# A change to a kernel

A Trainium2 kernel in raw Bass. Each change is traced through the code before it is run; then its result is given, and at the end why.

## The inputs

From the reference program:

~~~python
kernel_name = 'mk_seq_preln_d1_jaxref_r8_d16aee'
_drawn_inputs = setup_inputs
def setup_inputs(seed: int=0):
    np.random.seed(seed)
    _w = jnp.asarray
    def _L0_attn_setup():
        import jax, jax.numpy as jnp
        import numpy as np
        LN_EPS = 1e-05
        def _phi(x):
            return jax.nn.elu(x) + 1.0
        key = jax.random.key(seed)
        ks = jax.random.split(key, 5)
        B, N, D = (4, 1024, 128)
        s = 1.0 / np.sqrt(D)
        return {'H': jax.random.normal(ks[0], (B, N, D), dtype=jnp.float32), 'W_qkv': jax.random.normal(ks[1], (3 * D, D), dtype=jnp.float32) * s, 'b_qkv': jax.random.normal(ks[2], (3 * D,), dtype=jnp.float32) * 0.01, 'W_proj': jax.random.normal(ks[3], (D, D), dtype=jnp.float32) * s, 'b_proj': jax.random.normal(ks[4], (D,), dtype=jnp.float32) * 0.01, 'gamma': jnp.ones((D,), dtype=jnp.float32), 'beta': jnp.zeros((D,), dtype=jnp.float32)}
    _L0_attn_in = _L0_attn_setup()
    def _L0_ffn_setup():
        import jax, jax.numpy as jnp
        import numpy as np
        D_MODEL = 128
        HIDDEN = 512
        N_EXPERTS = 8
        TOP_K = 2
        key = jax.random.key(seed)
        k_x, k_r, k_w1, k_w2 = jax.random.split(key, 4)
        x = jax.random.normal(k_x, (2, 128, D_MODEL), dtype=jnp.float32)
        Wr = jax.random.normal(k_r, (D_MODEL, N_EXPERTS), dtype=jnp.float32) * 0.02
        W1 = jax.random.normal(k_w1, (N_EXPERTS, D_MODEL, HIDDEN), dtype=jnp.float32) * 0.02
        W2 = jax.random.normal(k_w2, (N_EXPERTS, HIDDEN, D_MODEL), dtype=jnp.float32) * 0.02
        return {'x': x, 'Wr': Wr, 'W1': W1, 'W2': W2}
    _L0_ffn_in = _L0_ffn_setup()
    _d = {'L0_attn_H': _L0_attn_in['H'], 'L0_attn_W_qkv': _L0_attn_in['W_qkv'], 'L0_attn_b_qkv': _L0_attn_in['b_qkv'], 'L0_attn_W_proj': _L0_attn_in['W_proj'], 'L0_attn_b_proj': _L0_attn_in['b_proj'], 'L0_attn_gamma': _L0_attn_in['gamma'], 'L0_attn_beta': _L0_attn_in['beta'], 'L0_ffn_Wr': _L0_ffn_in['Wr'], 'L0_ffn_W1': _L0_ffn_in['W1'], 'L0_ffn_W2': _L0_ffn_in['W2']}
    _x0 = _d['L0_attn_H']
    _d['L0_attn_H'] = jax.random.normal(jax.random.fold_in(jax.random.key(seed), 1), (16, 256, 128), dtype=_x0.dtype)
    del _x0
    return _d
def setup_inputs(seed=0):
    import zlib
    import numpy as np
    out = dict(_drawn_inputs(seed))
    spreads = {'L0_attn_gamma': (1.0, 0.2), 'L0_attn_beta': (0.0, 0.1)}
    factors = {'L0_ffn_Wr': 4.756, 'L0_ffn_W1': 4.547, 'L0_ffn_W2': 4.492}
    for name, (base, spread) in spreads.items():
        noise = np.random.default_rng([zlib.crc32(name.encode()), seed]).standard_normal(out[name].shape)
        drawn = base * np.exp(spread * noise) if base else spread * noise
        out[name] = jnp.asarray(drawn.astype(out[name].dtype))
    for name, factor in factors.items():
        out[name] = (out[name] * factor).astype(out[name].dtype)
    return out
~~~

## The kernel

This version passes the check below. Parts that the changes do not touch are left out, as marked.

~~~python
from contextlib import ExitStack
import concourse.bass as bass
from concourse import mybir
ALU = mybir.AluOpType
ACT = mybir.ActivationFunctionType
AX = mybir.AxisListType
F32 = mybir.dt.float32
F16 = mybir.dt.float16
BF16 = mybir.dt.bfloat16
I32 = mybir.dt.int32
P = 128
LN_EPS = 1e-5
DEN_MIN = 1e-6
NEG_HUGE = -3.0e38
class Item:
    def __init__(self, unroll, j, c, j_min=0):
        self.unroll, self.j, self.c = unroll, j, c
        self.n = unroll * j + c
        self.least = unroll * (j if isinstance(j, int) else j_min) + c
    def slot(self, k):
        return self.c % k
    def round(self):
        return self.j + self.c // self.unroll
    def least_round(self):
        return self.least // self.unroll
def build(nc, x, wqkv_t, b_all, wproj_t, gamma, beta, w_router, w1, w2, out):
    D = wproj_t.shape[0]
    TOK = x.shape[0] * x.shape[1] * x.shape[2] // D
    E = w_router.shape[1]
    HID = w1.shape[1] // E
    HEADS = 16
    HD = D // HEADS
    CH = HID // P
    TB = 2
    SEQ = TB * P
    NB = TOK // SEQ
    VW = D + HEADS
    UB = 4
    PT = 2 * TB
    REGION = TOK + P
    ROW = D + 4
    MEAN, RSTD, GATE, TOKEN = D, D + 1, D + 2, D + 3
    NT = TOK // P + E - 1
    UT = 6
    LAG_B, LAG_T = 8, 5
    assert D == P and NB % UB == 0 and HID % P == 0
    R = SEQ // HEADS
    assert R == HEADS == 16
    rows_dram = nc.dram_tensor("expert_rows", [E * REGION, ROW], F32, kind="Internal").ap()
    with ExitStack() as ctx:
        def sb(name, shape, dt=F32):
            return ctx.enter_context(nc.sbuf_tensor(name, shape, dt))
        def ps(name, shape):
            return ctx.enter_context(nc.psum_tensor(name, shape, F32))
        def sem(name):
            return ctx.enter_context(nc.semaphore(name))
# ... lines 57 to 75 left out
        before = sb("before", [P, P], F16)
# ... lines 77 to 90 left out
        moments = sb("moments", [P, 2, 3, TB, 2])
# ... lines 92 to 98 left out
        exp_k = sb("exp_k", [P, 2, TB, D])
        phi_q = sb("phi_q", [P, 2, SEQ])
        phi_k = sb("phi_k", [P, 2, TB, D])
        v_sb = sb("v_sb", [P, 2, TB, VW])
        kv_sb = sb("kv_sb", [P, 2, VW])
# ... lines 104 to 117 left out
        chosen = sb("chosen", [P, PT, E], F16)
# ... lines 119 to 126 left out
        pos_sel = sb("pos_sel", [P, PT, E])
# ... lines 128 to 153 left out
        sum_ps = bank[2][:, 0:VW]
        q_ps = bank[3][:, 0:SEQ]
        kv_ps = bank[4][:, :].rearrange("p (t c) -> p t c", t=TB)
        num_ps = bank[5][:, 0:TB * VW].rearrange("p (t c) -> p t c", t=TB)
        proj_ps = [bank[6 + h][:, :].rearrange("p (t k c) -> p t k c", t=TB, k=2) for h in range(2)]
        logit_ps = bank[2][:, 256:256 + PT * E].rearrange("p (t e) -> p t e", t=PT)
        rank_ps = bank[2][:, 320:320 + PT * E].rearrange("p (t e) -> p t e", t=PT)
        count_ps = bank[2][:, 384:384 + E]
        wr_mean_ps = bank[7][:, 0:E]
# ... lines 163 to 165 left out
        S = {n: sem(n) for n in (
# ... lines 167 to 169 left out
            "stats1_done", "moments1_done", "moments3_done", "eps_added", "rstd_done", "nb1_done",
            "xn_done", "xx_done", "resid_done", "xnT_in_ps", "xnT_done", "q_in_ps", "kv_in_ps",
            "expk_done", "v_done", "expq_done", "phik_done", "phiq_done", "sum_in_ps",
            "kvsum_done", "num_in_ps", "den_done", "rden_done", "attn_done", "regrouped_done",
            "attnT_in_ps", "attnT_done", "proj_in_ps", "moments2_done", "x1_done", "x1T_in_ps",
            "x1T_done", "stats3_done", "row_tail_done",
            "logits_in_ps", "logits_read", "top1_done", "is_top_done", "key_done",
            "top_key_done", "chosen_done", "rest_done", "top2_done", "diff_done", "gap_done",
            "exp_gap_done", "gate_den_done", "n_chosen_done", "ranks_in_ps", "pos_sel_done",
            "seen_done", "pos_done", "counts_in_ps", "table_step", "table_done",
            "got_n_done", "got_in_ps", "got_T_done", "w1_tile_done", "hid_in_ps", "hid_done",
# ... lines 181 to 185 left out
        X_CHUNKS = [(0, 1), (1, 2), (2, 4), (4, NB)]
        def pass_1(eng, step):
            def peeled(s):
                def at(lag):
                    return Item(UB, (s - lag) // UB, (s - lag) % UB) if 0 <= s - lag < NB else None
                step(s, at)
            first = 2 * UB
            for s in range(first):
                peeled(s)
            with eng.Fori(first // UB, NB // UB) as j:
                for u in range(UB):
                    step(u, lambda lag: Item(UB, j, u - lag, first // UB))
            for s in range(NB, NB + LAG_B):
                peeled(s)
        def pass_2(eng, step):
            def peeled(s):
                def at(lag):
                    return Item(UT, (s - lag) // UT, (s - lag) % UT) if 0 <= s - lag < NT else None
                step(at)
# ... lines 205 to 212 left out
        def pair(b):
            return UB // 2 * b.j + b.c // 2
        def span(b1, b5, b6):
            there = [k for k, b in enumerate((b1, b5, b6)) if b is not None]
            return (there[0], there[-1] + 1) if there else (0, 0)
        def u_count(b1, b5, b6):
            return next(b.n + lag for b, lag in ((b1, 1), (b5, 5), (b6, 6)) if b is not None)
        def x_tile(b, t):
            return x_sb[:, bass.ds(b.n, 1), t * D:t * D + D].rearrange("p a d -> p (a d)")
        block = ctx.enter_context(nc.Block())
        @block.sync
        def _(sp):
            def load_x(c):
                lo, hi = X_CHUNKS[c]
                sp.dma_start(x_sb[:, lo:hi, :], x[:, lo:hi, :]).then_inc(x_in[c], 16)
            load_x(0)
            sp.dma_start(wqkv[:, :], wqkv_t).then_inc(S["weights_in"], 16)
            load_x(1)
            load_x(2)
# ... lines 232 to 239 left out
            def step(at):
                t = at(0)
                if t is not None:
                    row = sp.value_load(tile_row[0:1, bass.ds(t.n, 1)], min_val=0, max_val=E * REGION - P)
                    if t.least >= UT:
                        sp.wait_ge(S["done_ready"], t.n - UT + 1)
                    sp.dma_start(got[:, t.slot(UT), :], rows_dram[bass.ds(row, P), :])\
                      .then_inc(got_in[t.slot(UT)], 16)
# ... lines 248 to 251 left out
        def _(pool):
# ... lines 253 to 274 left out
            def more_constants():
# ... lines 276 to 282 left out
                g.iota(first_key[:, :, :], pattern=[[0, PT], [-1, E]], base=E, channel_multiplier=0,
                       allow_small_or_imprecise_dtypes=True)
                g.iota(seen[:, :], pattern=[[REGION // P, E]], base=1, channel_multiplier=0,
                       allow_small_or_imprecise_dtypes=True)
                g.iota(token_no[:, :].rearrange("p (b t) -> p b t", t=TB), pattern=[[SEQ, NB], [1, TB]],
                       base=0, channel_multiplier=TB)
                g.iota(region_base[:, :], pattern=[[REGION, E]], base=P, channel_multiplier=0,
                       allow_small_or_imprecise_dtypes=True)
                g.iota(step_128[:, :, :], pattern=[[0, E], [P, TOK // P]], base=0, channel_multiplier=0,
                       allow_small_or_imprecise_dtypes=True)
                g.iota(tile_no[:, :], pattern=[[1, NT]], base=0, channel_multiplier=0,
                       allow_small_or_imprecise_dtypes=True)
                g.iota(tile_end[:, :], pattern=[[P, NT]], base=P, channel_multiplier=0,
                       allow_small_or_imprecise_dtypes=True).then_inc(S["pool_const"], 1)
            def write_padding(h):
                each = E // UB
                g.dma_start(rows_dram.rearrange("(e r) c -> r e c", e=E)[0:P, each * h:each * (h + 1)],
                            pad_rows[:, :].unsqueeze(1).to_broadcast([P, each, ROW]))\
                 .then_inc(rows_free[h], 16)
            def scatter(b, last, tile):
                g.indirect_dma_start(
                    out=rows_dram, in_=rows[:, (b.c - (not last)) % UB, tile, :],
                    out_offset=bass.IndirectOffsetOnAxis(
                        ap=pos[:, (b.c // 2) % 2, TB * last + tile:TB * last + tile + 1], axis=0),
                    in_offset=None, bounds_check=E * REGION - 1, oob_is_err=False)\
                 .then_inc(rows_free[(b.c - (not last)) % UB], 16)
            def step(u, at):
                b1, b2, b5, b6, b7, b8 = at(1), at(2), at(5), at(6), at(7), at(8)
                lo, hi = span(b1, b5, b6)
                if lo < hi:
                    pool.wait_ge(S["eps_added"], u_count(b1, b5, b6))
                    w = moments[:, u % 2, lo:hi, :, 1]
                    g.tensor_tensor(w, w, neg_half[:, lo:hi, :], ALU.pow).then_inc(S["rstd_done"], 1)
                if b1 is not None and b1.least < UB:
                    write_padding(b1.least)
                if b1 is not None and b1.least == UB:
                    more_constants()
                if b6 is not None:
                    if b6.least == 0:
                        pool.wait_ge(S["pool_const"], 5)
                    g.tensor_copy(rows[:, b6.slot(UB), :, TOKEN].bitcast(I32),
# ... lines 324 to 328 left out
                going = next(((b, last) for b, last in ((b7, 0), (b8, 1))
                              if b is not None and b.c % 2 == 1), None)
                if going:
                    if not going[1]:
# ... lines 333 to 337 left out
                if b2 is not None:
                    h = b2.slot(2)
                    if b2.least == 0:
                        pool.wait_ge(S["affine_in"], 32)
                    pool.wait_ge(S["xx_done"], b2.n + 1)
# ... lines 343 to 346 left out
            def step(at):
                t = at(5)
                if t is not None:
                    pool.wait_ge(S["done_ready"], t.n + 1)
                    pool.sem_inc(S["passed_gate"], 1)
                    g.indirect_dma_start(
                        out=out, out_offset=bass.IndirectOffsetOnAxis(
                            ap=done_token[:, t.slot(UT):t.slot(UT) + 1], axis=0),
                        in_=done[:, t.slot(UT), :], in_offset=None, bounds_check=TOK - 1, oob_is_err=False).then_inc(out_done[t.slot(UT)], 16)
            pass_2(pool, step)
        @block.tensor
        def _(pe):
            t_ = nc.tensor
            pe.wait_ge(S["pool_const"], 2)
            def step(u, at):
                b1, b2, b3, b4, b5, b6 = at(1), at(2), at(3), at(4), at(5), at(6)
                closes = b6 is not None and b6.c % 2 == 1
                n = pair(b6) if closes else None
                if b3 is not None:
                    h = b3.slot(2)
                    pe.wait_ge(S["phik_done"], b3.n + 1)
                    pe.wait_ge(S["v_done"], b3.n + 1)
                    if closes:
                        pe.wait_ge(S["logits_read"], n + 1)
                    for t in range(TB):
                        mm = t_.matmul(sum_ps, phi_k[:, h, t, :], v_sb[:, h, t, :],
                                       start=t == 0, stop=t == TB - 1)
                    mm.then_inc(S["sum_in_ps"], 1)
                if b2 is not None:
                    h = b2.slot(2)
                    if b2.least == 0:
                        pe.wait_ge(S["weights_in"], 16)
                        pe.wait_ge(S["dve_const"], 2)
                    pe.wait_ge(S["xnT_done"], b2.n + 1)
                    for t in range(TB):
                        t_.matmul(kv_ps[:, t, :], ones_b[:, 0:P], bias3[:, D:3 * D], start=True, stop=False)
                        mm = t_.matmul(kv_ps[:, t, :], xnT[:, h, P * t:P * t + P], wqkv[:, D:3 * D],
                                       start=False, stop=True)
                    mm.then_inc(S["kv_in_ps"], 1)
                if b4 is not None:
                    h = b4.slot(2)
                    pe.wait_ge(S["regrouped_done"], b4.n + 1)
                    for t in range(TB):
                        mm = t_.transpose(attnT_ps[:, P * t:P * t + P],
                                          regrouped[:, h, t, :, :].rearrange("p d r -> p (d r)"), ident[:, :])
                    mm.then_inc(S["attnT_in_ps"], 1)
                if b2 is not None:
                    h = b2.slot(2)
                    if b2.least >= 1:
                        pe.wait_ge(S["phiq_done"], b2.n)
                    t_.matmul(q_ps, bias3[:, 0:D], ones_b[:, :], start=True, stop=False)
                    t_.matmul(q_ps, wqkv[:, 0:D], xnT[:, h, :], start=False, stop=True)\
                      .then_inc(S["q_in_ps"], 1)
                if b3 is not None:
                    h = b3.slot(2)
                    pe.wait_ge(S["kvsum_done"], b3.n + 1)
                    pe.wait_ge(S["phiq_done"], b3.n + 1)
                    for t in range(TB):
                        mm = t_.matmul(num_ps[:, t, :], phi_q[:, h, P * t:P * t + P], kv_sb[:, h, :],
                                       start=True, stop=True)
                    mm.then_inc(S["num_in_ps"], 1)
                if b5 is not None:
                    pe.wait_ge(S["x1_done"], b5.n + 1)
                    if b4 is not None:
                        pe.wait_ge(S["attnT_done"], b4.n + 1)
                    for t in range(TB):
                        mm = t_.transpose(x1T_ps[:, P * t:P * t + P], rows[:, b5.slot(UB), t, 0:D], ident[:, :])
                    mm.then_inc(S["x1T_in_ps"], 1)
                if closes:
                    if b6.least == 1:
                        pe.wait_ge(S["pool_const"], 5)
                    pe.wait_ge(S["chosen_done"], n + 1)
                    if b6.least >= 2:
                        pe.wait_ge(S["seen_done"], n)
                    t_.matmul(rank_ps, ones_h[:, :], seen[:, :].unsqueeze(1).to_broadcast([P, PT, E]),
                              start=True, stop=False)
                    for t in range(PT - 1):
                        t_.matmul(rank_ps[:, t + 1:PT, :], ones_h[:, :],
                                  chosen[:, t:t + 1, :].to_broadcast([P, PT - 1 - t, E]),
                                  start=False, stop=False)
                    t_.matmul(rank_ps, before[:, :], chosen[:, :, :], start=False, stop=True)\
                      .then_inc(S["ranks_in_ps"], 1)
                if b4 is not None:
                    h = b4.slot(2)
                    pe.wait_ge(S["attnT_done"], b4.n + 1)
                    if b4.least == 0:
                        pe.wait_ge(S["proj_const"], 2)
                        pe.wait_ge(S["router_const"], 1)
                    for t in range(TB):
                        t_.matmul(proj_ps[h][:, t, :, :], ones_b[:, 0:P], bias3[:, 3 * D:5 * D],
                                  start=True, stop=False)
                        mm = t_.matmul(proj_ps[h][:, t, :, :], attnT[:, h, P * t:P * t + P], wproj2[:, :, :],
                                       start=False, stop=True)
                    mm.then_inc(S["proj_in_ps"], 1)
                if b5 is not None:
                    h = b5.slot(2)
                    pe.wait_ge(S["x1T_done"], b5.n + 1)
                    if closes:
                        pe.wait_ge(S["pos_sel_done"], n + 1)
                    for t in range(TB):
                        mm = t_.matmul(logit_ps[:, TB * h + t, :], x1T[:, h, P * t:P * t + P], wr_c[:, :],
                                       start=True, stop=True)
                    mm.then_inc(S["logits_in_ps"], 1)
                if b1 is not None:
                    h = b1.slot(2)
                    pe.wait_ge(S["xn_done"], b1.n + 1)
                    for t in range(TB):
                        mm = t_.transpose(xnT_ps[:, P * t:P * t + P], xn[:, h, t, :], ident[:, :])
                    mm.then_inc(S["xnT_in_ps"], 1)
                    if b1.least == 0:
                        pe.wait_ge(S["weights_in"], 48)
                        t_.matmul(wr_mean_ps, averaging[:, :], wr[:, :], start=True, stop=True)\
                          .then_inc(S["router_mean_in_ps"], 1)
            pass_1(pe, step)
            pe.wait_ge(S["seen_done"], NB // 2)
            pe.wait_ge(S["pos_sel_done"], NB // 2)
            t_.matmul(count_ps, ones_h[:, :], seen[:, :], start=True, stop=True).then_inc(S["counts_in_ps"], 1)
            pe.wait_ge(S["ffn_in"], 32)
            pe.wait_ge(S["table_done"], 1)
            def step(at):
                t3, t4, t5 = at(3), at(4), at(5)
                if t3 is not None:
                    h = t3.slot(2)
                    pe.wait_ge(S["got_n_done"], t3.n + 1)
                    t_.transpose(got_ps[h], got_n[:, h, :], ident[:, :]).then_inc(S["got_in_ps"], 1)
                if t4 is not None:
                    h = t4.slot(2)
                    pe.wait_ge(S["got_T_done"], t4.n + 1)
                    pe.wait_ge(S["w1_tile_done"], t4.n + 1)
                    for c in range(CH):
                        mm = t_.matmul(hid_ps[h][:, c, :], w1_tile[:, h, P * c:P * c + P], got_T[:, h, :],
                                       start=True, stop=True)
                    mm.then_inc(S["hid_in_ps"], 1)
                if t5 is not None:
                    h = t5.slot(2)
                    expert = pe.value_load(tile_expert[0:1, bass.ds(t5.n, 1)], min_val=0, max_val=E - 1)
                    pe.wait_ge(S["hid_done"], t5.n + 1)
                    if t5.least >= 2:
                        pe.wait_ge(S["done_ready"], t5.n - 1)
                    for c in range(CH):
                        mm = t_.matmul(y_ps[h], hid[:, h, c, :], w2_sb[:, bass.ds(expert * HID + P * c, P)],
                                       start=c == 0, stop=c == CH - 1)
                    mm.then_inc(S["y_in_ps"], 1)
            pass_2(pe, step)
        @block.scalar
        def _(act):
            a = nc.scalar
            act.dma_start(bias_f[0:65, 0:4 * D], b_all.partition_broadcast(65)).then_inc(S["bias_in"], 16)
            act.dma_start(gamma_b[:, :], gamma.partition_broadcast(P)).then_inc(S["affine_in"], 16)
            act.dma_start(beta_b[:, :], beta.partition_broadcast(P)).then_inc(S["affine_in"], 16)
            def step(u, at):
                b1, b2, b4, b5, b6 = at(1), at(2), at(4), at(5), at(6)
                if b2 is not None:
                    h = b2.slot(2)
                    for t in range(TB):
                        i = a.activation(xx[:, h, t, :], x_tile(b2, t), ACT.Identity,
                                         bias=nb1[:, h, t:t + 1], scale=rp1[:, h, t:t + 1])
                    i.then_inc(S["xx_done"], 1)
                if b2 is not None:
                    h = b2.slot(2)
                    act.wait_ge(S["kv_in_ps"], b2.n + 1)
                    a.copy(v_sb[:, h, :, 0:D], kv_ps[:, :, D:2 * D]).then_inc(S["v_done"], 1)
                if b4 is not None:
                    act.wait_ge(S["attnT_in_ps"], b4.n + 1)
                    a.copy(attnT[:, b4.slot(2), :], attnT_ps).then_inc(S["attnT_done"], 1)
                if b2 is not None:
                    h = b2.slot(2)
                    a.activation(exp_k[:, h, :, :], kv_ps[:, :, 0:D], ACT.Exp, bias=-1.0).then_inc(S["expk_done"], 1)
                    act.wait_ge(S["q_in_ps"], b2.n + 1)
                    a.activation(exp_q[:, h, :], q_ps, ACT.Exp, bias=-1.0).then_inc(S["expq_done"], 1)
                if b5 is not None:
                    act.wait_ge(S["x1T_in_ps"], b5.n + 1)
                    a.copy(x1T[:, b5.slot(2), :], x1T_ps).then_inc(S["x1T_done"], 1)
                if b1 is not None:
                    h = b1.slot(2)
                    act.wait_ge(S["nb1_done"], b1.n + 1)
                    for t in range(TB):
                        i = a.activation(xn[:, h, t, :], x_tile(b1, t), ACT.Identity,
                                         bias=nb1[:, h, t:t + 1], scale=moments[:, u % 2, 0, t, 1:2])
                    i.then_inc(S["xn_done"], 1)
                if b6 is not None and b6.c % 2 == 1:
                    act.wait_ge(S["gap_done"], pair(b6) + 1)
                    a.activation(exp_gap[:, :], gap[:, :], ACT.Exp).then_inc(S["exp_gap_done"], 1)
                if b4 is not None:
                    h = b4.slot(2)
                    act.wait_ge(S["proj_in_ps"], b4.n + 1)
                    for t in range(TB):
                        i = a.activation(squares[:, h, t, :], proj_ps[h][:, t, 0, :], ACT.Square, scale=D ** -0.5,
                                         accum_out=moments[:, (u + 1) % 2, 1, t, 1:2])
                    i.then_inc(S["moments2_done"], 1)
                if b1 is not None:
                    act.wait_ge(S["xnT_in_ps"], b1.n + 1)
                    a.copy(xnT[:, b1.slot(2), :], xnT_ps).then_inc(S["xnT_done"], 1)
            pass_1(act, step)
            def step(at):
                t3, t5 = at(3), at(5)
                if t5 is not None:
                    h = t5.slot(2)
                    act.wait_ge(S["hid_in_ps"], t5.n + 1)
                    a.activation(hid[:, h, :, :], hid_ps[h], ACT.Gelu).then_inc(S["hid_done"], 1)
                if t3 is not None:
                    h = t3.slot(2)
                    act.wait_ge(S["got_in_ps"], t3.n + 1)
                    a.copy(got_T[:, h, :], got_ps[h]).then_inc(S["got_T_done"], 1)
            pass_2(act, step)
        @block.vector
        def _(dve):
            v = nc.vector
            v.memset(bias3[:, :], 0.0).then_inc(S["bias_step"], 1)
            v.memset(ones_b[:, :], 1.0)
            v.memset(ones_h[:, :], 1.0)
            v.memset(v_sb[:, :, :, D:VW], 1.0)
            ROWS = slice(0, 65)
            def split_high(lo, hi, name, at_step):
                v.tensor_copy(bias_h[ROWS, lo:hi], bias_f[ROWS, lo:hi]).then_inc(S[name], 1)
                dve.wait_ge(S[name], at_step + 1)
                v.tensor_tensor(bias_r[ROWS, lo:hi], bias_f[ROWS, lo:hi], bias_h[ROWS, lo:hi], ALU.subtract)\
                 .then_inc(S[name], 1)
            def split_low(lo, hi, name, at_step, ready, by):
                dve.wait_ge(S[name], at_step + 2)
                v.tensor_copy(bias_m[64:65, lo:hi], bias_r[64:65, lo:hi]).then_inc(S[name], 1)
                v.tensor_copy(bias3[0:1, lo:hi], bias_h[0:1, lo:hi])
                dve.wait_ge(S[name], at_step + 3)
                v.tensor_tensor(bias_s[64:65, lo:hi], bias_r[64:65, lo:hi], bias_m[64:65, lo:hi], ALU.subtract)\
                 .then_inc(S[name], 1)
                v.tensor_copy(bias3[32:33, lo:hi], bias_r[32:33, lo:hi])
                dve.wait_ge(S[name], at_step + 4)
                v.tensor_copy(bias3[64:65, lo:hi], bias_s[64:65, lo:hi]).then_inc(S[ready], by)
            def prepare_biases():
                dve.wait_ge(S["bias_in"], 16)
                dve.wait_ge(S["bias_step"], 1)
                v.tensor_scalar_add(bias_f[ROWS, 0:2 * D], bias_f[ROWS, 0:2 * D], 1.0).then_inc(S["bias_step"], 1)
                dve.wait_ge(S["bias_step"], 2)
                split_high(0, 3 * D, "bias_step", 2)
            def finish_biases():
                split_low(0, 3 * D, "bias_step", 2, "dve_const", 2)
            def prepare_projection():
                dve.wait_ge(S["affine_in"], 32)
                dve.wait_ge(S["weights_in"], 48)
                v.tensor_reduce(wproj_mean[:, :], wproj[:, :], AX.X, ALU.add)
                v.tensor_reduce(bias_mean[ROWS, :], bias_f[ROWS, 3 * D:4 * D], AX.X, ALU.add).then_inc(S["proj_step"], 1)
                dve.wait_ge(S["router_mean_in_ps"], 1)
                v.tensor_tensor(wr_c[:, :], wr[:, :], wr_mean_ps, ALU.subtract).then_inc(S["router_const"], 1)
                dve.wait_ge(S["proj_step"], 1)
                v.tensor_scalar_mul(wproj_mean[:, :], wproj_mean[:, :], 1.0 / D)
                v.tensor_scalar_mul(bias_mean[ROWS, :], bias_mean[ROWS, :], 1.0 / D).then_inc(S["proj_step"], 1)
                dve.wait_ge(S["proj_step"], 2)
                v.scalar_tensor_tensor(bias_f[ROWS, 4 * D:5 * D], bias_f[ROWS, 3 * D:4 * D],
                                       bias_mean[ROWS, 0:1], gamma_b[ROWS, :], ALU.subtract, ALU.mult)
                v.tensor_scalar(bias_f[ROWS, 3 * D:4 * D], bias_f[ROWS, 3 * D:4 * D],
                                bias_mean[ROWS, 0:1], None, ALU.subtract).then_inc(S["proj_step"], 1)
                v.tensor_scalar(wproj2[:, 0, :], wproj[:, :], wproj_mean[:, 0:1], None, ALU.subtract)
                v.scalar_tensor_tensor(wproj2[:, 1, :], wproj[:, :], wproj_mean[:, 0:1], gamma_b[:, :],
                                       ALU.subtract, ALU.mult).then_inc(S["proj_const"], 1)
                dve.wait_ge(S["proj_step"], 3)
                split_high(3 * D, 5 * D, "proj_step", 3)
                split_low(3 * D, 5 * D, "proj_step", 3, "proj_const", 1)
            def stats(tag, b, out_stat, src):
                for t in range(TB):
                    i = v.bn_stats(out_stat[:, b.slot(2), t, :], src(t))
                i.then_inc(S[f"stats{tag}_done"], 1)
            def aggregate(tag, b, out_mv, stat):
                dve.wait_ge(S[f"stats{tag}_done"], b.n + 1)
                dve.sem_inc(S["passed_gate"], 1)
                for t in range(TB):
                    i = v.bn_aggr(out_mv(t), stat[:, b.slot(2), t, :])
                i.then_inc(S[f"moments{tag}_done"], 1)
            def per_expert(a):
                return a[:, :].unsqueeze(2).to_broadcast([P, PT, E])
            def step(u, at):
                b0, b1, b2, b3, b4, b5, b6 = at(0), at(1), at(2), at(3), at(4), at(5), at(6)
                closes = b6 is not None and b6.c % 2 == 1
                n = pair(b6) if closes else None
                half = (b6.c // 2) % 2 if closes else None
                if closes:
                    dve.wait_ge(S["logits_in_ps"], b6.n + 1)
                    v.tensor_copy(logits[:, :, :], logit_ps).then_inc(S["logits_read"], 1)
                if closes:
                    dve.wait_ge(S["logits_read"], n + 1)
                    v.tensor_reduce(top1[:, :], logits[:, :, :], AX.X, ALU.max).then_inc(S["top1_done"], 1)
                lo, hi = span(b1, b5, b6)
                if lo < hi:
# ... lines 629 to 635 left out
                    v.tensor_scalar_add(w, w, LN_EPS).then_inc(S["eps_added"], 1)
                if b1 is not None and b1.least == 0:
                    prepare_biases()
                if b4 is not None:
                    h = b4.slot(2)
                    dve.wait_ge(S["rden_done"], b4.n + 1)
                    v.tensor_tensor(attn[:, h, :, :].rearrange("p d (t g) -> p t g d", t=TB),
                                    num_ps[:, :, 0:D].rearrange("p t (g d) -> p t g d", g=HEADS),
                                    rden[:, h, :, :].unsqueeze(3).to_broadcast([P, TB, HEADS, HD]),
                                    ALU.mult).then_inc(S["attn_done"], 1)
                if closes:
                    dve.wait_ge(S["top1_done"], n + 1)
                    v.tensor_tensor(is_top[:, :, :], logits[:, :, :], per_expert(top1), ALU.is_equal)\
                     .then_inc(S["is_top_done"], 1)
                if b4 is not None:
                    h = b4.slot(2)
                    dve.wait_ge(S["attn_done"], b4.n + 1)
                    v.transpose(regrouped[:, h, :, :, :].rearrange("p a d r -> p d a r"),
                                attn[:, h, :, :]).then_inc(S["regrouped_done"], 1)
                if closes:
                    if b6.least == 1:
                        dve.wait_ge(S["pool_const"], 5)
                    dve.wait_ge(S["is_top_done"], n + 1)
                    v.tensor_tensor(key[:, :, :], is_top[:, :, :], first_key[:, :, :], ALU.mult)\
                     .then_inc(S["key_done"], 1)
                if b3 is not None:
                    h = b3.slot(2)
                    if b3.least == 0:
                        dve.wait_ge(S["pool_const"], 4)
                    dve.wait_ge(S["sum_in_ps"], b3.n + 1)
                    v.tensor_tensor(kv_sb[:, h, :], sum_ps, head_mask[:, :], ALU.mult)\
                     .then_inc(S["kvsum_done"], 1)
                if closes:
                    dve.wait_ge(S["key_done"], n + 1)
                    v.tensor_reduce(top_key[:, :], key[:, :, :], AX.X, ALU.max).then_inc(S["top_key_done"], 1)
                if b0 is not None:
                    if isinstance(b0.n, int):
                        for c, (first, _) in enumerate(X_CHUNKS):
                            if b0.n == first:
                                dve.wait_ge(x_in[c], 16)
                    stats(1, b0, stat1, lambda t: x_tile(b0, t))
                if closes:
                    dve.wait_ge(S["top_key_done"], n + 1)
                    v.tensor_tensor(chosen[:, :, :], key[:, :, :], per_expert(top_key), ALU.is_equal)\
                     .then_inc(S["chosen_done"], 1)
                if closes:
                    dve.wait_ge(S["chosen_done"], n + 1)
                    v.scalar_tensor_tensor(rest[:, :, :], chosen[:, :, :], NEG_HUGE, logits[:, :, :],
                                           ALU.mult, ALU.add).then_inc(S["rest_done"], 1)
                if b5 is not None:
                    dve.wait_ge(S["rstd_done"], u_count(b1, b5, b6))
                    dve.wait_ge(S["resid_done"], b5.n + 1)
                    dve.wait_ge(rows_free[b5.slot(UB)], 16 * (1 + TB * b5.round()))
                    for t in range(TB):
                        i = v.scalar_tensor_tensor(rows[:, b5.slot(UB), t, 0:D], proj_ps[b5.slot(2)][:, t, 1, :],
                                                   moments[:, u % 2, 1, t, 1:2], resid[:, b5.slot(UB), t, :],
                                                   ALU.mult, ALU.add)
                    i.then_inc(S["x1_done"], 1)
                if b3 is not None:
                    h = b3.slot(2)
                    dve.wait_ge(S["num_in_ps"], b3.n + 1)
                    v.tensor_scalar_max(den[:, h, :, :], num_ps[:, :, D:VW], DEN_MIN).then_inc(S["den_done"], 1)
                if closes:
                    dve.wait_ge(S["rest_done"], n + 1)
                    v.tensor_reduce(top2[:, :], rest[:, :, :], AX.X, ALU.max).then_inc(S["top2_done"], 1)
                if closes:
                    v.tensor_reduce(n_chosen[:, :], chosen[:, :, :].rearrange("p t e -> p e t"), AX.X, ALU.add)\
                     .then_inc(S["n_chosen_done"], 1)
                if closes:
                    dve.wait_ge(S["top2_done"], n + 1)
                    v.tensor_tensor(diff[:, :], top2[:, :], top1[:, :], ALU.subtract).then_inc(S["diff_done"], 1)
                if b0 is not None:
                    aggregate(1, b0, lambda t: moments[:, (u + 1) % 2, 0, t, :], stat1)
                if b1 is not None:
                    h = b1.slot(2)
                    dve.wait_ge(S["rstd_done"], u_count(b1, b5, b6))
                    v.scalar_tensor_tensor(nb1[:, h, :], moments[:, u % 2, 0, :, 0], -1.0,
                                           moments[:, u % 2, 0, :, 1], ALU.mult, ALU.mult)
                    v.tensor_scalar_add(rp1[:, h, :], moments[:, u % 2, 0, :, 1], 1.0).then_inc(S["nb1_done"], 1)
                    if b1.least == 0:
                        finish_biases()
                if b5 is not None:
                    dve.wait_ge(S["x1_done"], b5.n + 1)
                    stats(3, b5, stat3, lambda t: rows[:, b5.slot(UB), t, 0:D])
                if closes:
                    dve.wait_ge(S["row_tail_done"], b6.n + 1)
                    dve.wait_ge(S["diff_done"], n + 1)
                    v.tensor_tensor(gap[:, :].rearrange("p (b t) -> p b t", b=2),
                                    diff[:, :].rearrange("p (b t) -> p b t", b=2),
                                    rows[:, 2 * half:2 * half + 2, :, RSTD], ALU.mult).then_inc(S["gap_done"], 1)
                if b2 is not None:
                    h = b2.slot(2)
                    dve.wait_ge(S["expk_done"], b2.n + 1)
                    v.scalar_tensor_tensor(phi_k[:, h, :, :], exp_k[:, h, :, :], 1.0, kv_ps[:, :, 0:D],
                                           ALU.min, ALU.max).then_inc(S["phik_done"], 1)
                if b3 is not None:
                    h = b3.slot(2)
                    dve.wait_ge(S["den_done"], b3.n + 1)
                    v.reciprocal(rden[:, h, :, :], den[:, h, :, :]).then_inc(S["rden_done"], 1)
                if closes:
                    dve.wait_ge(S["ranks_in_ps"], n + 1)
                    v.tensor_tensor(pos_sel[:, :, :], rank_ps, chosen[:, :, :], ALU.mult)\
                     .then_inc(S["pos_sel_done"], 1)
                if closes:
                    dve.wait_ge(S["n_chosen_done"], n + 1)
                    v.tensor_tensor(seen[:, :], seen[:, :], n_chosen[:, :], ALU.add).then_inc(S["seen_done"], 1)
                if closes:
                    dve.wait_ge(S["pos_sel_done"], n + 1)
                    with nc.allow_low_precision("row numbers are whole and below 2^24"):
                        v.tensor_reduce(pos[:, half, :], pos_sel[:, :, :], AX.X, ALU.add)
                if closes:
                    dve.wait_ge(S["exp_gap_done"], n + 1)
                    v.tensor_scalar_add(gate_den[:, :], exp_gap[:, :], 1.0).then_inc(S["gate_den_done"], 1)
                if b2 is not None:
                    h = b2.slot(2)
                    dve.wait_ge(S["expq_done"], b2.n + 1)
                    v.scalar_tensor_tensor(phi_q[:, h, :].rearrange("p (c r) -> p r c", r=R),
                                           exp_q[:, h, :].rearrange("p (r c) -> p r c", r=R), 1.0,
                                           q_ps.rearrange("p (r c) -> p r c", r=R), ALU.min, ALU.max)\
                     .then_inc(S["phiq_done"], 1)
                if closes:
                    dve.wait_ge(S["gate_den_done"], n + 1)
                    v.reciprocal(rows[:, 2 * half:2 * half + 2, :, GATE],
                                 gate_den[:, :].rearrange("p (b t) -> p b t", b=2)).then_inc(S["pos_done"], 1)
                if b5 is not None:
                    aggregate(3, b5, lambda t: moments[:, (u + 1) % 2, 2, t, :], stat3)
                if b1 is not None and b1.least == 0:
                    prepare_projection()
            pass_1(dve, step)
            count = [0]
            def link(ins):
                count[0] += 1
                ins.then_inc(S["table_step"], 1)
                dve.wait_ge(S["table_step"], count[0])
            v.memset(reached[:, :, 0:1], 1.0)
            dve.wait_ge(S["counts_in_ps"], 1)
            link(v.tensor_tensor(n_tok[:, :], count_ps, region_base[:, :], ALU.subtract))
            link(v.tensor_tensor(over[:, :, :], n_tok[:, :].unsqueeze(2).to_broadcast([P, E, TOK // P]),
                                 step_128[:, :, :], ALU.is_gt))
            link(v.tensor_reduce(n_tiles[:, :], over[:, :, :], AX.X, ALU.add))
            link(v.tensor_tensor(tiles_m[:, :, :], n_tiles[:, :].unsqueeze(1).to_broadcast([P, E, E]),
                                 upto[:, :, :], ALU.mult))
            link(v.tensor_reduce(tiles_upto[:, :], tiles_m[:, :, :], AX.X, ALU.add))
            v.tensor_tensor(reached[:, :, 1:E + 1], tile_no[:, :].unsqueeze(2).to_broadcast([P, NT, E]),
                            tiles_upto[:, :].unsqueeze(1).to_broadcast([P, NT, E]), ALU.is_ge)
            link(v.tensor_tensor(tiles_before[:, :], tiles_upto[:, :], n_tiles[:, :], ALU.subtract))
            v.tensor_tensor(mine[:, :, :], reached[:, :, 0:E], reached[:, :, 1:E + 1], ALU.subtract)
            link(v.scalar_tensor_tensor(row_base[:, :], tiles_before[:, :], float(P), count_ps, ALU.mult, ALU.add))
            link(v.tensor_tensor(row_of[:, :, :], row_base[:, :].unsqueeze(1).to_broadcast([P, NT, E]),
                                 tile_end[:, :].unsqueeze(2).to_broadcast([P, NT, E]), ALU.subtract))
            v.tensor_reduce(passed[:, :], reached[:, :, 1:E + 1], AX.X, ALU.add)
            link(v.tensor_tensor(row_sel[:, :, :], row_of[:, :, :], mine[:, :, :], ALU.mult))
            v.tensor_scalar_min(tile_expert[:, :], passed[:, :], float(E - 1))
            with nc.allow_low_precision("row numbers are whole and below 2^24"):
                v.tensor_reduce(tile_row[:, :], row_sel[:, :, :], AX.X, ALU.add).then_inc(S["table_done"], 1)
            dve.wait_ge(S["table_done"], 1)
            dve.wait_ge(S["ffn_in"], 32)
            def step(at):
                t2, t3, t5 = at(2), at(3), at(5)
                if t3 is not None:
                    h = t3.slot(2)
                    expert = dve.value_load(tile_expert[0:1, bass.ds(t3.n, 1)], min_val=0, max_val=E - 1)
                    if t3.least >= 2:
                        dve.wait_ge(S["hid_in_ps"], t3.n - 1)
                    v.tensor_copy(w1_tile[:, h, :], w1_sb[:, bass.ds(expert * HID, HID)])\
                     .then_inc(S["w1_tile_done"], 1)
                if t2 is not None:
                    h = t2.slot(2)
                    s = t2.slot(UT)
                    dve.wait_ge(got_in[s], 16 * (t2.round() + 1))
                    if t2.least >= 2:
                        dve.wait_ge(S["got_in_ps"], t2.n - 1)
                    v.tensor_scalar(got_n[:, h, :], got[:, s, 0:D], got[:, s, MEAN:MEAN + 1],
                                    got[:, s, RSTD:RSTD + 1], ALU.subtract, ALU.mult).then_inc(S["got_n_done"], 1)
                if t5 is not None:
                    h = t5.slot(2)
                    s = t5.slot(UT)
                    dve.wait_ge(S["y_in_ps"], t5.n + 1)
                    if t5.least >= UT:
                        dve.wait_ge(out_done[s], 16 * t5.round())
                    v.tensor_copy(done_token[:, s:s + 1], got[:, s, TOKEN:TOKEN + 1].bitcast(I32))
                    v.scalar_tensor_tensor(done[:, s, :], y_ps[h], got[:, s, GATE:GATE + 1], got[:, s, 0:D],
                                           ALU.mult, ALU.add).then_inc(S["done_ready"], 1)
            pass_2(dve, step)
def kernel(L0_attn_H, L0_attn_W_qkv, L0_attn_b_qkv, L0_attn_W_proj, L0_attn_b_proj, L0_attn_gamma,
# ... lines 821 to 824 left out
    H = np.asarray(L0_attn_H)
    B, N, D = H.shape
    W1, W2 = np.asarray(L0_ffn_W1), np.asarray(L0_ffn_W2)
    E, _, HID = W1.shape
    bias = np.concatenate([np.asarray(L0_attn_b_qkv), np.asarray(L0_attn_b_proj)])
    split = (B, 16, 2, 4, 2, D)
    x = H.reshape(split).transpose(3, 2, 1, 0, 4, 5).reshape(128, B, 2 * D)
    wproj_t = np.asarray(L0_attn_W_proj).T.reshape(2, 4, 2, 8, D).transpose(3, 2, 1, 0, 4).reshape(D, D)
    arrays = {
        "x": x,
        "wqkv_t": np.asarray(L0_attn_W_qkv).T,
        "b_all": bias,
        "wproj_t": wproj_t,
        "gamma": np.asarray(L0_attn_gamma),
# ... lines 839 to 843 left out
    arrays = {k: np.ascontiguousarray(a) for k, a in arrays.items()}
    nc = bacc.Bacc("TRN2", target_bir_lowering=False, num_devices=1)
    args = [nc.dram_tensor(k, a.shape, F32, kind="ExternalInput").ap() for k, a in arrays.items()]
    args.append(nc.dram_tensor("out", [B * N, D], F32, kind="ExternalOutput").ap())
# ... lines 848 to 851 left out
~~~

## The check

Each version is built for the chip and then run in the instruction-level simulator with its race detector on. The run must end, and the outputs must be finite and agree with the reference within bounds. A version can fail by a data race, a semaphore race, a deadlock, NaN or inf, wrong values, a read of memory that it has not written, or a refusal by the build. The simulator fills memory that was never written with NaN and refuses most reads of bytes that still belong to an earlier tile.

## Change 1, to the kernel above

~~~diff
--- before.py
+++ after.py
@@ -390,6 +390,14 @@
                         mm = t_.transpose(attnT_ps[:, P * t:P * t + P],
                                           regrouped[:, h, t, :, :].rearrange("p d r -> p (d r)"), ident[:, :])
                     mm.then_inc(S["attnT_in_ps"], 1)
+                if b3 is not None:
+                    h = b3.slot(2)
+                    pe.wait_ge(S["kvsum_done"], b3.n + 1)
+                    pe.wait_ge(S["phiq_done"], b3.n + 1)
+                    for t in range(TB):
+                        mm = t_.matmul(num_ps[:, t, :], phi_q[:, h, P * t:P * t + P], kv_sb[:, h, :],
+                                       start=True, stop=True)
+                    mm.then_inc(S["num_in_ps"], 1)
                 if b2 is not None:
                     h = b2.slot(2)
                     if b2.least >= 1:
@@ -397,14 +405,6 @@
                     t_.matmul(q_ps, bias3[:, 0:D], ones_b[:, :], start=True, stop=False)
                     t_.matmul(q_ps, wqkv[:, 0:D], xnT[:, h, :], start=False, stop=True)\
                       .then_inc(S["q_in_ps"], 1)
-                if b3 is not None:
-                    h = b3.slot(2)
-                    pe.wait_ge(S["kvsum_done"], b3.n + 1)
-                    pe.wait_ge(S["phiq_done"], b3.n + 1)
-                    for t in range(TB):
-                        mm = t_.matmul(num_ps[:, t, :], phi_q[:, h, P * t:P * t + P], kv_sb[:, h, :],
-                                       start=True, stop=True)
-                    mm.then_inc(S["num_in_ps"], 1)
                 if b5 is not None:
                     pe.wait_ge(S["x1_done"], b5.n + 1)
                     if b4 is not None:
@@ -506,12 +506,12 @@
                     h = b2.slot(2)
                     act.wait_ge(S["kv_in_ps"], b2.n + 1)
                     a.copy(v_sb[:, h, :, 0:D], kv_ps[:, :, D:2 * D]).then_inc(S["v_done"], 1)
+                    a.activation(exp_k[:, h, :, :], kv_ps[:, :, 0:D], ACT.Exp, bias=-1.0).then_inc(S["expk_done"], 1)
                 if b4 is not None:
                     act.wait_ge(S["attnT_in_ps"], b4.n + 1)
                     a.copy(attnT[:, b4.slot(2), :], attnT_ps).then_inc(S["attnT_done"], 1)
                 if b2 is not None:
                     h = b2.slot(2)
-                    a.activation(exp_k[:, h, :, :], kv_ps[:, :, 0:D], ACT.Exp, bias=-1.0).then_inc(S["expk_done"], 1)
                     act.wait_ge(S["q_in_ps"], b2.n + 1)
                     a.activation(exp_q[:, h, :], q_ps, ACT.Exp, bias=-1.0).then_inc(S["expq_done"], 1)
                 if b5 is not None:
@@ -714,9 +714,15 @@
                     v.tensor_scalar_add(rp1[:, h, :], moments[:, u % 2, 0, :, 1], 1.0).then_inc(S["nb1_done"], 1)
                     if b1.least == 0:
                         finish_biases()
+                    if b1.least == 1:
+                        prepare_projection()
                 if b5 is not None:
                     dve.wait_ge(S["x1_done"], b5.n + 1)
                     stats(3, b5, stat3, lambda t: rows[:, b5.slot(UB), t, 0:D])
+                if closes:
+                    dve.wait_ge(S["ranks_in_ps"], n + 1)
+                    v.tensor_tensor(pos_sel[:, :, :], rank_ps, chosen[:, :, :], ALU.mult)\
+                     .then_inc(S["pos_sel_done"], 1)
                 if closes:
                     dve.wait_ge(S["row_tail_done"], b6.n + 1)
                     dve.wait_ge(S["diff_done"], n + 1)
@@ -733,10 +739,6 @@
                     dve.wait_ge(S["den_done"], b3.n + 1)
                     v.reciprocal(rden[:, h, :, :], den[:, h, :, :]).then_inc(S["rden_done"], 1)
                 if closes:
-                    dve.wait_ge(S["ranks_in_ps"], n + 1)
-                    v.tensor_tensor(pos_sel[:, :, :], rank_ps, chosen[:, :, :], ALU.mult)\
-                     .then_inc(S["pos_sel_done"], 1)
-                if closes:
                     dve.wait_ge(S["n_chosen_done"], n + 1)
                     v.tensor_tensor(seen[:, :], seen[:, :], n_chosen[:, :], ALU.add).then_inc(S["seen_done"], 1)
                 if closes:
@@ -759,8 +761,6 @@
                                  gate_den[:, :].rearrange("p (b t) -> p b t", b=2)).then_inc(S["pos_done"], 1)
                 if b5 is not None:
                     aggregate(3, b5, lambda t: moments[:, (u + 1) % 2, 2, t, :], stat3)
-                if b1 is not None and b1.least == 0:
-                    prepare_projection()
             pass_1(dve, step)
             count = [0]
             def link(ins):
~~~

### Trace

1. Hunks in order.
 - PE: the `num_ps` block (bank 5; waits `kvsum_done`, `phiq_done`; increments `num_in_ps`) moves ahead of the `q_ps` block (bank 3).
 - ACT: the `exp_k` activation (reads bank 4, increments `expk_done`) moves ahead of the `attnT` copy.
 - DVE: `prepare_projection()` moves from the end of the step with `b1.least == 0` to mid-step with `b1.least == 1`.
 - DVE: the `pos_sel` multiply (reads `rank_ps`, bank 2; waits `ranks_in_ps`) moves ahead of `gap`, `phi_k` and `rden`. Its old place and the old call are deleted.

2. PE num, waits. At step 3, b3=0 and b2=1: `kvsum_done >= 1`, `phiq_done >= 1`. DVE forms `kv_sb` after `sum_in_ps >= 1`, which PE issues first in the step. `phi_q` of block 0 was issued on DVE in step 2. In step 10 (b3=7) the values are 8 and 8, from the same places. DVE reaches `kvsum_done` with `rden_done`, `attn_done`, top-k waits and `sum_in_ps` before it, none needing `q_in_ps` of this step. In step 18, b3=15 and b2 is absent; the values are 16 and 16. No cycle.

3. Does num(b3) overwrite `num_ps` while DVE reads block b4? The readers are `den` and `attn`. PE has waited `regrouped_done >= b4.n + 1`; the transpose behind it waited `attn_done >= b4.n + 1`, and `attn` waited `rden_done`, which follows `den_done`. Bank 5 is quiet. The next access, `den`, waits `num_in_ps >= b3.n + 1`. At step 3 b4 is absent and nothing was read before.

4. q(b2) now follows num. `phiq_done >= b2.n` equals b3.n+1, already met. `phi_q` slots: DVE writes block b2 into the slot num(b4) read one step earlier, after `expq_done`, after `q_in_ps`, which follows that matmul; MATMULs complete in program order, as the Trainium skill's TensorE page states. Safe.

5. ACT `exp_k`. It sits behind `kv_in_ps >= b2.n + 1`. Could DVE still read the old `exp_k[:, h]` for b2.n-2? PE waited `phik_done >= b3.n + 1` before writing kv(b2), so both earlier `phi_k` are done. Bank 4: DVE's `phi_k` waits `expk_done`, and ACT queue is strict FIFO with v copy ahead; PE's next kv write waits `phik_done`. The `attnT` copy is only delayed by `exp_k` behind kv(b2), which PE issues before the attnT transposes and which needs `xnT_done` from the previous step.

6. `prepare_projection` runs how often? Steps 0 to 7 are peeled, so `b1.least == 1` at step 2 only; in the loop j_min=2 and c=u-1 give least >= 7. Once.
 Its waits: `affine_in` 32 and `weights_in` 48 come from DMAs (some sync lines are left out, but the PE prints the same 48 wait in step 1). `router_mean_in_ps` comes at the end of PE step 1, needing `xn_done >= 1`, from `nb1_done` in DVE step 1. Available without DVE finishing step 2.
 Its consumers: PE waits `proj_const >= 2` and `router_const >= 1` at b4.least 0, step 4. Increments 1 (`wproj2`) and 1 (`split_low`) total 2.

7. Does the later call collide with PE? It writes `bias3` columns 3D:5D while PE may read 0:3D in step 2: disjoint. `wr_mean_ps` is bank 7; the next bank 7 writer printed is proj for block 1 at step 5, behind `router_const`. `finish_biases` used `bias_step` and columns 0:3D, another semaphore. The `proj_step` counts 1, 2, 3, then 4 upward keep their order.

8. `pos_sel` earlier: deadlock? Step 7 closes with b6=1, n=0. PE reaches ranks after sum, kv, attnT, num, q and x1T. Needed, beside `phik_done`, `v_done`, `xnT_done` and `phiq_done` from step 6: `logits_read >= 1`, `regrouped_done`, `kvsum_done`, `x1_done` (b5=2), `attnT_done` (b4=3), `pool_const` 5, `chosen_done >= 1`. DVE issues all its own before the new wait. `attnT_done` needs ACT past xx, v and `exp_k`, which need `kv_in_ps` only. Neither `phik_done` of b2 nor `gap_done` is needed. Step 9, n=1: `seen_done >= 1`, from step 7. Step 21 (b6=15, n=7): b5 and b4 are absent, `seen_done >= 7`. Clear.

9. `pos_sel` data. The former reader, the `pos` reduce of the previous pair, is behind on DVE with many completed waits since. Bank 2: PE's logits wait `pos_sel_done >= n + 1`; sum_ps was read before num's `kvsum_done`. `seen` is rewritten after the `ranks_in_ps` wait, still earlier in the DVE queue. The `pos` reduce keeps its `pos_sel_done` wait.

10. `gap` now waits behind ranks, delaying `exp_gap` on ACT; PE's path to ranks stops at `attnT_done`, ahead of that on ACT. Partly hidden Pool lines (`row_tail_done`) are not changed.

11. No fault emerged. The riskiest new access is DVE's earlier blocking on `ranks_in_ps`, closed because `x1_done` and `chosen_done` precede it on DVE; next is num into bank 5, closed by `pe.wait_ge(S["regrouped_done"], b4.n + 1)`. The forecast is a pass.

Verdict before the run: it passes the check (chance of passing: 92 in 100).

### Result

The version failed with a data race.

~~~text
RaceCondition: Single-core race (core 0)
WRITE(moments) without proper synchronization with prior op READ(moments) which is Activation instruction #4, but this WRITE is only synchronized with Activation instructions through #0.
Prior Instruction I-2390 : ACT Activation wait:S[nb1_done]>=1 out=[dt.float32@xn_set:[[512, 128], [1, 128]]] in=[dt.float32@x_sb_set:[[4096, 128], [1, 128]], dt.float32@nb1_set:[[4, 128], [1, 1]], dt.float32@moments_set+13:[[24, 128], [1, 1]], 0] func=ActivationFunctionType.Identity 
Current Instruction I-2872 : DVE BNStatsAggregate out=[dt.float32@moments_set+12:[[24, 128], [1, 2]]] in=[dt.float32@stat1_set:[[24, 128], [1, 6]]] 
~~~

## Trying a fix

The message sets ACT's `xn` activation (I-2390, `nb1_done` >= 1, reading `moments` +13) against DVE's `bn_aggr` (I-2872, writing from +12). Offset 12 is half 1: block 0's step-1 `xn` reads it, and step 2's `aggregate(1, b0, ...)` rewrites it for block 2. Before the change, `prepare_projection()` ended DVE step 1; its `router_mean_in_ps` wait followed PE's `xn_done >= 1`, hence that read. Deleting the `b1.least == 0` call removed this order, and the new call follows the aggregate. From step 3 on, `sum_in_ps` precedes the aggregate, and PE issues that sum after its previous step's `xn_done` wait. Step 2 has no b3, so it alone lacks order. It needs `xn_done >= 1` before the aggregate; a direct wait there keeps the projection work moved. Steps 0 and 1 rewrite nothing ACT has read.

~~~diff
--- before.py
+++ after.py
@@ -706,4 +706,6 @@
                     v.tensor_tensor(diff[:, :], top2[:, :], top1[:, :], ALU.subtract).then_inc(S["diff_done"], 1)
                 if b0 is not None:
+                    if b0.least == 2:
+                        dve.wait_ge(S["xn_done"], 1)
                     aggregate(1, b0, lambda t: moments[:, (u + 1) % 2, 0, t, :], stat1)
                 if b1 is not None:
~~~

The increment of `xn_done` sits on the last of block 0's two activations, so the wait covers both `moments` reads. ACT needs only `nb1_done >= 1` from DVE step 1, hence no cycle. Later increments come from ACT in order after the counted one, so the semaphore is not raced. The condition holds once, in peeled step 2. The remaining risk is a second race hidden by the early stop, in the moved `num`, `exp_k` or `pos_sel` blocks; their recounted waits hold. Chance of passing: 90 in 100.

The patched version passed the check.

The run confirms that the wait at `b0.least == 2` closes the reported race and that no second fault stood behind it in the simulator; the patched version was not run on a chip. It cures the fault. The cost is one overlap: in step 2, DVE's block 2 aggregate can no longer run ahead of ACT's block 0 `xn`. All of the change's moves remain.

## Why change 1 failed

The rule that decides the case is the message's own: a write must be synchronized with the prior read of the same bytes, here by another engine. The Trainium skill's architecture page likewise calls unsynced concurrent access to the same memory a real hazard.

Before the change, the protection was a side effect of `dve.wait_ge(S["router_mean_in_ps"], 1)`, a wait meant for `wr_mean_ps`.

On a chip with ACT late, block 0 could be normalized with block 2's statistics (not run).

The trace in hindsight. Step 6 was incomplete, though its counts hold. It counted how often `prepare_projection` runs and whether `router_mean_in_ps` would be available, but did not ask what that wait had ordered at its old place. Steps 6 and 7 treated the move as a matter of availability, consumers and collisions of its own buffers, and no step visited `moments`.

The printed code showed the gap. Listing DVE's printed waits from `nb1_done` of block 0 to the step 2 aggregate gives none that follows ACT's `xn`: `bias_step` and `stats1_done` are DVE's own, and `x_in` comes from DMA. A few lines ahead of `eps_added` are left out, but the message confirms that no wait there covers the read. The parity arithmetic `u % 2` against `(u + 1) % 2` names the reader two blocks back.

Step 11 therefore ranked the wrong accesses as riskiest, and its forecast of a pass was false. The checks of banks 2 to 5, the `proj_const` count and the deadlock paths stand when recounted, and the patched version keeps those moves.

To carry over. When a block holding a cross-engine wait moves later, list every buffer the engine writes or reads between the old and new places. Then find, in the first peeled steps too, which remaining wait covers the last access on another engine that each must follow: for a write the last reader or writer, for a read the last writer, and in PSUM, where two engines' reads of one bank and quadrant collide too, the last access of either kind to that bank and quadrant.
